# A change to a kernel

A Trainium2 kernel in Tile. Each change is traced through the code before it is run; then its result is given, and at the end why.

## The inputs

From the reference program:

~~~python
kernel_name = 'mk_prb_d2_jaxref_r8_0c3c84'
~~~

The reference program's inputs, by name, type and shape:

~~~text
L0_attn_x: float32 [8, 512, 128]
L0_attn_Q: float32 [64, 128, 16]
L0_attn_K: float32 [64, 128, 16]
L0_attn_V: float32 [64, 128, 16]
L0_attn_W: float32 [128, 64, 16]
L0_ffn_router_weight: float32 [32, 128]
L0_ffn_e_score_bias: float32 [32]
L0_ffn_gate_up_proj: float32 [32, 128, 128]
L0_ffn_down_proj: float32 [32, 128, 64]
L0_ffn_shared_gate_w: float32 [128, 128]
L0_ffn_shared_up_w: float32 [128, 128]
L0_ffn_shared_down_w: float32 [128, 128]
L1_attn_norm_w: float32 [128]
L1_attn_Wq: float32 [128, 128]
L1_attn_Wk: float32 [128, 64]
L1_attn_Wv: float32 [128, 64]
L1_attn_Wo: float32 [128, 128]
L1_attn_gate: float32 []
L1_attn_log_temperature: float32 []
L1_ffn_qweights: int32 [6, 128, 128]
L1_ffn_scales: float32 [6, 128, 8]
L1_ffn_biases: float32 [6, 128]
L1_ffn_lora_a: float32 [6, 32, 128]
L1_ffn_lora_b: float32 [6, 128, 32]
L1_ffn_ln_gamma: float32 [3, 128]
L1_ffn_ln_beta: float32 [3, 128]
~~~

## The kernel

This version passes the check below. Parts that the changes do not touch are left out, as marked.

~~~python
import math
from contextlib import ExitStack, contextmanager
import concourse.bass as bass
import concourse.tile as tile
from concourse import mybir
from concourse._compat import with_exitstack
from concourse.masks import make_causal_mask, make_identity
F32 = mybir.dt.float32
I32 = mybir.dt.int32
U32 = mybir.dt.uint32
AF = mybir.ActivationFunctionType
ALU = mybir.AluOpType
AX = mybir.AxisListType
P = 128
B, L, D = 8, 512, 128
NT = L // P
TT = B * NT
LN_EPS = 1e-5
H0, DK0 = 16, 64
NPAIR = H0 // 2
E, I_E, TOP_K = 32, 64, 6
XW = D + E
NH = 2
TH = TT // NH
NS, GS = 128, 8
NG = NS // GS
SCATTERS = 8
FIRST_SLOTS = 27
assert TH * P * TOP_K + E * (P - 1) < (NS + 1) * P
NEG_PAD = -3.0e38
TAKEN = -3.2e38
H1, KV1, DK1 = 4, 2, 32
RMS_EPS = 1e-6
L2_EPS2 = 1e-24
NBLK, GROUP, RANK = 3, 16, 32
MASKED = -1.0e30
HUGE = 3.0e38
@with_exitstack
def kernel_body(ctx: ExitStack, tc: tile.TileContext, a: dict, out: bass.AP):
    nc = tc.nc
    const = ctx.enter_context(tc.tile_pool(name="const", bufs=1))
    work = ctx.enter_context(tc.tile_pool(name="work", bufs=2))
    small = ctx.enter_context(tc.tile_pool(name="small", bufs=6))
    banks = {}
    @contextmanager
    def psum(**bufs):
        assert sum(bufs.values()) <= 8
        with tc.tile_pool(name="ps", bufs=1, space=bass.MemoryType.PSUM) as pool:
            outer, banks["pool"], banks["bufs"] = dict(banks), pool, bufs
            yield
            banks.clear()
            banks.update(outer)
    def bank(tag, name):
        return banks["pool"].tile([P, 512], F32, tag=tag, name=name, bufs=banks["bufs"][tag])
    def bank_a(name):
        return bank("a", name)
    def bank_b(name):
        return bank("b", name)
    def bank_c(name):
        return bank("c", name)
    x_b, x_in = [], a["x"].rearrange("b (t p) d -> b p t d", p=P)
    for b in range(B):
        t = const.tile([P, NT, D], F32, name=f"x_{b}", tag=f"x_{b}")
        nc.sync.dma_start(out=t, in_=x_in[b])
        x_b.append(t)
    def load(name, shape, src, dtype=F32, pool=const, eng=None):
        t = pool.tile(shape, dtype, name=f"{name}_sb", tag=f"{name}_sb", bufs=1)
        (eng or nc.scalar).dma_start(out=t, in_=src)
        return t
    layer0, layer1, token_rows = ExitStack(), ExitStack(), ExitStack()
    xp = token_rows.enter_context(tc.tile_pool(name="xe", bufs=1, side="right"))
    rows = ctx.enter_context(tc.tile_pool(name="rows", bufs=1, space=bass.MemoryType.DRAM))
    w0 = layer0.enter_context(tc.tile_pool(name="w0", bufs=1))
    wq = load("wq", [P, H0 * DK0], a["Q"], pool=w0)
    wk = load("wk", [P, H0 * DK0], a["K"], pool=w0)
    wv = load("wv", [P, H0 * DK0], a["V"], pool=w0)
    wz = load("wz", [P, NPAIR, D], a["W"].rearrange("(c p) d -> p c d", p=P), pool=w0)
    wr = load("wr", [P, E], a["router"], pool=w0)
    ebias = load("ebias", [P, E], a["ebias"].partition_broadcast(P), pool=w0)
    wsgu = load("wsgu", [P, 2, P], a["shared_gu"], pool=w0)
    wsd = load("wsd", [P, D], a["shared_down"], pool=w0)
    ident = const.tile([P, P], F32, name="ident")
    make_identity(nc, ident)
    mask = const.tile([P, L], F32, name="mask")
    nc.gpsimd.memset(mask, 0.0)
    make_causal_mask(nc, mask[:, L - P :], MASKED)
    neg_half = const.tile([P, 32], F32, name="neg_half")
    nc.gpsimd.memset(neg_half, -0.5)
    ones = w0.tile([P, P], F32, name="ones")
    nc.gpsimd.memset(ones, 1.0)
    earlier = w0.tile([P, P], F32, name="earlier")
# ... lines 92 to 95 left out
    number_i = w0.tile([P, 1], I32, name="number_i")
    nc.gpsimd.iota(number_i, pattern=[[0, 1]], base=0, channel_multiplier=1)
    number = w0.tile([P, 1], F32, name="number")
    nc.vector.tensor_copy(number, number_i)
    def inv_sqrt(dst, src, scale, eps, lower=None):
        n = src.free_size()
        t = small.tile([P, n], F32, name="isq", tag="isq")
        if lower is None:
            nc.vector.tensor_scalar(t, src, scale, eps, ALU.mult, ALU.add)
        else:
            nc.vector.tensor_scalar(t, src, scale, lower, ALU.mult, ALU.max)
        nc.gpsimd.tensor_tensor(dst, t, neg_half[:, :n], ALU.pow)
    def ln_stats(rows):
        n = len(rows)
        mv = small.tile([P, n, 2], F32, name="mv", tag="mv")
        for t, r in enumerate(rows):
            st = small.tile([P, 6], F32, name="bn", tag="bn")
            nc.vector.bn_stats(st, r)
            nc.vector.bn_aggr(mv[:, t, :], st)
        rstd = small.tile([P, n], F32, name="rstd", tag="rstd")
        inv_sqrt(rstd, mv[:, :, 1], 1.0, LN_EPS)
        return mv, rstd
    def normalised(dst, src, mv, rstd, t):
        nc.vector.tensor_scalar(
            dst, src, mv[:, t, 0:1], rstd[:, t : t + 1], ALU.subtract, ALU.mult
        )
    def transposed(dst, src, copy):
        ps = bank_b("tp")
        for t in range(NT):
            nc.tensor.transpose(ps[:, t * P : (t + 1) * P], src[:, t, :], ident)
        copy(dst, ps)
    stage = ExitStack()
    stage.enter_context(psum(b=4))
    tmp = stage.enter_context(tc.tile_pool(name="tmp", bufs=1))
    norm_w = load("norm_w", [P, 1], a["norm_w"], pool=tmp)
    wqkv_in = load("wqkv", [P, 256], a["wqkv"], pool=tmp)
    wo = load("wo", [P, D], a["wo"])
    gate = load("gate", [P, 1], a["gate"].partition_broadcast(P))
    logt = load("logt", [P, 1], a["logt"].partition_broadcast(P), pool=tmp)
    qw = load("qw", [P, 2 * NBLK, D], a["qweights"].rearrange("n o d -> o n d"), I32, pool=tmp)
    qs = load("qs", [P, 2 * NBLK, D // GROUP], a["scales"].rearrange("n o g -> o n g"), pool=tmp)
# ... lines 137 to 139 left out
    bias_col = load("bias_col", [P, 2 * NBLK], a["biases_t"])
    gamma = load("gamma", [P, NBLK], a["gamma"])
    beta = load("beta", [P, NBLK], a["beta"])
    zero = w0.tile([P, 2 * XW], F32, name="zero")
    nc.gpsimd.memset(zero, 0.0)
    xs, ys = [], []
    for h in range(NH):
        xs.append(rows.tile([NS * P, XW], F32, name=f"xs_{h}", tag=f"xs_{h}"))
        ys.append(rows.tile([NS * P, D], F32, name=f"ys_{h}", tag=f"ys_{h}"))
        flat = xs[h].rearrange("(p c r) w -> c p r w", p=P, c=NS // 32)
        for c in range(NS // 32):
            nc.scalar.dma_start(
                out=flat[c].rearrange("p (r two) w -> p r (two w)", two=2),
                in_=zero[:, None, :].to_broadcast([P, 16, 2 * XW]),
            )
    nc.vector.tensor_scalar_mul(wz, wz, 1.0 / H0)
    nc.vector.tensor_scalar_mul(wsd, wsd, 0.5)
    xe = xp.tile([P, TT, XW], F32, name="xe")
    xnT = []
    for b in range(B):
        mv, rstd = ln_stats([x_b[b][:, t, :] for t in range(NT)])
        xn = xe[:, b * NT : (b + 1) * NT, :D]
        for t in range(NT):
            normalised(xn[:, t, :], x_b[b][:, t, :], mv, rstd, t)
        xt = w0.tile([P, L], F32, name=f"xnT_{b}", tag=f"xnT_{b}")
        transposed(xt, xn, nc.scalar.copy)
        xnT.append(xt)
    slot_ids = w0.tile([1, NH * NS], I32, name="slot_ids")
    index = w0.tile([P, TT, TOP_K], U32, name="index")
    with tc.tile_pool(name="route", bufs=1) as rp:
        ex = rp.tile([P, TT, E], F32, name="ex")
        half = TT // 2
        for g in range(2):
            lg = bank_b("lg").rearrange("p (t e) -> p t e", e=E)
            for t in range(half):
                b, tb = divmod(g * half + t, NT)
                nc.tensor.matmul(
                    lg[:, t, :], lhsT=xnT[b][:, tb * P : (tb + 1) * P], rhs=wr,
                    start=True, stop=True,
                )
            mx = rp.tile([P, half], F32, name="mx", tag="mx", bufs=2)
            nc.vector.tensor_reduce(mx, lg, AX.X, ALU.max)
            nc.vector.tensor_tensor(
                ex[:, g * half : (g + 1) * half, :], lg,
# ... lines 184 to 186 left out
        rs = rp.tile([P, TT], F32, name="rs")
        nc.vector.tensor_reduce(rs, ex, AX.X, ALU.add)
        nc.vector.reciprocal(rs, rs)
        rw = rp.tile([P, TT, E], F32, name="rw")
        nc.vector.tensor_tensor(rw, ex, rs[:, :, None].to_broadcast([P, TT, E]), ALU.mult)
        cor = rp.tile([P, TT, E + 2], F32, name="cor")
# ... lines 193 to 196 left out
        top = rp.tile([P, TT, 8], F32, name="top")
        left = rp.tile([P, TT, E + 2], F32, name="left")
        for t in range(TT):
            nc.vector.max(top[:, t, :], cor[:, t, :E])
        nc.gpsimd.memset(top[:, :, TOP_K:], NEG_PAD)
        for t in range(TT):
            nc.vector.match_replace(left[:, t, :], top[:, t, :], cor[:, t, :], TAKEN)
        nc.vector.tensor_tensor(ex, left[:, :, :E], cor[:, :, :E], ALU.not_equal)
        nc.vector.tensor_tensor(rw, rw, ex, ALU.mult)
        ts = rp.tile([P, TT], F32, name="ts")
        nc.vector.tensor_reduce(ts, rw, AX.X, ALU.add)
        nc.vector.tensor_scalar_max(ts, ts, 1e-12)
        nc.vector.reciprocal(ts, ts)
        nc.vector.tensor_tensor(
            xe[:, :, D:], rw, ts[:, :, None].to_broadcast([P, TT, E]), ALU.mult
        )
        sums = ex.rearrange("p (h t) e -> p h t e", h=NH)
        for s in (1, 2, 4, 8):
            longer = rp.tile([P, NH, TH, E], F32, name="sums", tag="sums", bufs=2)
            nc.gpsimd.tensor_copy(longer[:, :, :s], sums[:, :, :s])
            nc.vector.tensor_tensor(
                longer[:, :, s:], sums[:, :, s:], sums[:, :, : TH - s], ALU.add
            )
            sums = longer
        counts = bank_b("counts")[:, : NH * E].rearrange("p (h e) -> p h e", h=NH)
        ranks = []
        for h in range(NH):
            rank = bank_b("rank")
            nc.tensor.matmul(
                rank, lhsT=earlier, rhs=ex[:, h * TH : (h + 1) * TH, :].rearrange("p t e -> p (t e)"),
                start=True, stop=False,
            )
# ... lines 229 to 236 left out
        whole = rp.tile([P, NH, E], I32, name="whole")
        nc.vector.tensor_scalar(whole, counts, float(P - 1), None, ALU.add)
        nc.vector.tensor_scalar(whole, whole, 7, None, ALU.arith_shift_right)
        slots = rp.tile([P, NH, E], F32, name="slots")
        nc.vector.tensor_copy(slots, whole)
        ends = slots
        for s in (1, 2, 4, 8, 16):
            longer = rp.tile([P, NH, E], F32, name="ends", tag="ends", bufs=2)
# ... lines 245 to 249 left out
        base = rp.tile([P, NH, E], F32, name="base")
        nc.vector.tensor_tensor(base, ends, slots, ALU.subtract)
        nc.vector.tensor_scalar(base, base, float(P), 1.0, ALU.mult, ALU.add)
        for h in range(NH):
            nc.vector.tensor_tensor(
                rw[:, h * TH : (h + 1) * TH, :], ranks[h],
                base[:, h, None, :].to_broadcast([P, TH, E]), ALU.add,
            )
        nc.vector.tensor_tensor(rw, rw, ex, ALU.mult)
        for t in range(TT):
            nc.vector.max(top[:, t, :], rw[:, t, :])
        nc.vector.tensor_scalar(index, top[:, :, :TOP_K], -1.0, None, ALU.add)
        before = rp.tile([P, NH, E], F32, name="before")
        nc.vector.tensor_tensor(
            before, number[:, None, :].to_broadcast([P, NH, E]), ends, ALU.is_ge
        )
        owner = rp.tile([P, NH], F32, name="owner")
        nc.vector.tensor_reduce(owner, before, AX.X, ALU.add)
        owner_i = rp.tile([P, NH], I32, name="owner_i")
        nc.vector.tensor_scalar(owner_i, owner, float(E - 1), None, ALU.min)
        owners = rows.tile([NH, NS], I32, name="owners")
        nc.sync.dma_start(out=owners.rearrange("h s -> s h"), in_=owner_i)
        nc.sync.dma_start(out=slot_ids, in_=owners.rearrange("(o h) s -> o (h s)", o=1))
    wqkv = const.tile([P, 256], F32, name="wqkv")
    nc.vector.tensor_scalar_mul(wqkv, wqkv_in, norm_w)
    tscale = const.tile([P, 1], F32, name="tscale")
    nc.scalar.activation(tscale, logt, AF.Exp)
    bias1 = const.tile([P, NBLK, D], F32, name="bias1")
    first_row = const.tile([P, P], F32, name="first_row")
# ... lines 279 to 284 left out
    for n in range(2 * NBLK):
        w = work.tile([P, D // GROUP, GROUP], F32, name="deq", tag="deq", bufs=2)
# ... lines 287 to 296 left out
        wt = const.tile([P, D], F32, name=f"wT_{n}", tag=f"wT_{n}")
# ... lines 298 to 300 left out
    STEPS = ((3,), (2, 0), (1,))
    N0 = B * NPAIR
    load_of = {"dve": 0.0, "act": 0.0}
    def evacuate(dst, src, n, scale=None):
        dve, act = 0.16 + n * 1.04e-3, 0.2 + n * 0.75e-3
        if load_of["dve"] + dve <= load_of["act"] + act:
            load_of["dve"] += dve
            if scale is None:
                nc.vector.tensor_copy(dst, src)
            else:
                nc.vector.tensor_scalar_mul(dst, src, scale)
        else:
            load_of["act"] += act
            if scale is None:
                nc.scalar.copy(dst, src)
            else:
                nc.scalar.mul(dst, src, scale)
    att0 = ExitStack()
    ap = att0.enter_context(tc.tile_pool(name="att0", bufs=2))
    att0.enter_context(psum(s=3, t=2, y=1, m=2))
    qk, vals, probs, pts, ssums, yts, scores = {}, {}, {}, {}, {}, {}, {}
    divided, shared = {}, {}
    def project_qk(n, which):
        b, c = divmod(n, NPAIR)
        ps = bank("m", "qk_ps")
        w = (wq, wk)[which]
        nc.tensor.matmul(
            ps, lhsT=w[:, c * P : (c + 1) * P], rhs=xnT[b], start=True, stop=True
        )
        t = ap.tile([P, L], F32, name="qkT", tag=f"qkT{which}")
        evacuate(t, ps, L, None if which else 1.0 / D)
        qk[n, which] = t
    def project_v(b, g, t):
        if t == 0:
            vals[b, g] = ap.tile([P, NT, 512], F32, name="vs", tag="vs")
        ps = bank("m", "v_ps")
        nc.tensor.matmul(
            ps, lhsT=xnT[b][:, t * P : (t + 1) * P], rhs=wv[:, g * 512 : (g + 1) * 512],
            start=True, stop=True,
        )
        evacuate(vals[b, g][:, t, :], ps, 512)
    def spans(step):
        off = 0
        for i in STEPS[step]:
            yield i, off, (i + 1) * P
            off += (i + 1) * P
    def scores_of(n, step):
        qT, kT = qk[n, 0], qk[n, 1]
        sc = [bank("s", "sc") for _ in range(2)]
        for i, off, w in spans(step):
            for j in range(2):
                r = slice(j * DK0, (j + 1) * DK0)
                nc.tensor.matmul(
                    sc[j][:, off : off + w], lhsT=qT[r, i * P : (i + 1) * P],
                    rhs=kT[r, :w], start=True, stop=True,
                )
        neg = ap.tile([P, 2, L], F32, name="neg", tag="neg")
        nmax = small.tile([P, 4], F32, name="nmax", tag="nmax")
        for k, (i, off, w) in enumerate(spans(step)):
            for j in range(2):
                nc.vector.tensor_tensor_reduce(
                    out=neg[:, j, off : off + w], in0=sc[j][:, off : off + w],
                    in1=mask[:, L - w :], scale=-1.0, scalar=HUGE, op0=ALU.add,
                    op1=ALU.min, accum_out=nmax[:, 2 * k + j : 2 * k + j + 1],
                )
                load_of["dve"] += 0.24 + w * 1.06e-3
        scores[n, step] = neg, nmax
    def exponentials(n, step):
        b, c = divmod(n, NPAIR)
        if (c, step) == (0, 0):
            ssums[b] = ap.tile([P, 2, NPAIR, NT], F32, name="ssum", tag="ssum")
        neg, nmax = scores.pop((n, step))
        pr = ap.tile([P, 2, L], F32, name="pr", tag="pr")
        for k, (i, off, w) in enumerate(spans(step)):
            for j in range(2):
                nc.scalar.activation(
                    pr[:, j, off : off + w], neg[:, j, off : off + w], AF.Exp,
                    bias=nmax[:, 2 * k + j : 2 * k + j + 1], scale=-1.0,
                    accum_out=ssums[b][:, j, c, i : i + 1],
                )
                load_of["act"] += 0.46 + w * 0.86e-3
        probs[n, step] = pr
    def transposes(n, step):
        if step == 0:
            pts[n] = ap.tile([P, 2, 4 * NT, P], F32, name="pT", tag="pT")
        pr, pt = probs.pop((n, step)), pts[n]
        blocks = 2 if step == 2 else 4
        first = STEPS[step][0]
        tp = [bank("t", "pt_ps") for _ in range(1 if step == 2 else 2)]
        for j in range(2):
            ps, at = (tp[0], j * 2) if step == 2 else (tp[j], 0)
            for k in range(blocks):
                nc.tensor.transpose(
                    ps[:, (at + k) * P : (at + k + 1) * P], pr[:, j, k * P : (k + 1) * P],
                    ident,
                )
            if step != 2:
                evacuate(
                    pt[:, j, first :: NT, :], ps.rearrange("p (k q) -> p k q", q=P), 512
                )
        if step == 2:
            evacuate(
                pt[:, :, first : first + 2 * NT : NT, :],
                tp[0].rearrange("p (j k q) -> p j k q", j=2, q=P), 512,
            )
    def values(n):
        b, c = divmod(n, NPAIR)
        pt, vs = pts.pop(n), vals[b, c // 4]
        y = bank("y", "yps")
        for k, lo, hi, i in ((0, 1, 4, 1), (0, 14, 15, 0), (1, 5, 8, 1), (2, 10, 12, 2), (3, 15, 16, 3)):
            for j in range(2):
                h = (2 * c + j) % 8
                nc.tensor.matmul(
                    y[j * DK0 : (j + 1) * DK0, i * P : (i + hi - lo) * P],
                    lhsT=vs[:, k, h * DK0 : (h + 1) * DK0],
                    rhs=pt[:, j, lo:hi, :].rearrange("p s q -> p (s q)"),
                    start=(lo == 1), stop=(k == NT - 1),
                )
        yts[n] = ap.tile([P, L], F32, name="yT", tag="yT", bufs=11)
        evacuate(yts[n], y, L)
    def divisors(b):
        rinv = ap.tile([P, 2 * NPAIR * NT], F32, name="rinv", tag="rinv")
        nc.vector.reciprocal(rinv, ssums.pop(b).rearrange("p j c i -> p (j c i)"))
        ps = bank("m", "rT_ps")
        nc.tensor.transpose(ps[: 2 * NPAIR * NT, :P], rinv, ident)
        rT = ap.tile([2 * NPAIR * NT, P], F32, name="rT", tag="rT", bufs=1)
        nc.vector.tensor_copy(rT, ps[: 2 * NPAIR * NT, :P])
        sums = rows.tile([2, NPAIR, L], F32, name=f"sums_{b}", tag=f"sums_{b}")
        nc.sync.dma_start(
            out=sums.rearrange("j c (i q) -> (j c i) q", q=P), in_=rT
        )
        for c in range(0, NPAIR, 2):
            rb = divided[b, c] = ap.tile([P, 2, L], F32, name="rb", tag="rb")
            for j in range(2):
                nc.sync.dma_start(
                    out=rb[j * DK0 : (j + 1) * DK0],
                    in_=sums[j, c : c + 2].partition_broadcast(DK0),
                )
    def divide(b, c):
        rb = divided.pop((b, c))
        for i in range(2):
            yt = yts[b * NPAIR + c + i]
            nc.vector.tensor_tensor(yt, yt, rb[:, i, :], ALU.mult)
            load_of["dve"] += 0.69
    def shared_expert(b):
        ps = [bank("m", "sgu_ps") for _ in range(2)]
        for k in range(2):
            nc.tensor.matmul(ps[k], lhsT=wsgu[:, k, :], rhs=xnT[b], start=True, stop=True)
        shared[b] = ap.tile([P, L], F32, name="hs", tag="hs", bufs=1)
        gated(shared[b], *ps)
    def gated(dst, g_ps, u_ps):
        th = ap.tile([P, L], F32, name="th", tag="th", bufs=1)
        nc.scalar.activation(th, g_ps, AF.Tanh, scale=0.5)
        nc.vector.scalar_tensor_tensor(th, th, 1.0, g_ps, ALU.add, ALU.mult)
        nc.vector.tensor_tensor(dst, th, u_ps, ALU.mult)
        load_of["act"] += 0.6
        load_of["dve"] += 1.4
    def output(b):
        z = bank("m", "z").rearrange("p (t d) -> p t d", d=D)
        hs = shared.pop(b)
        for t in range(NT):
# ... lines 462 to 468 left out
            )
        for c in range(NPAIR):
            del yts[b * NPAIR + c]
        nc.vector.tensor_tensor(x_b[b], x_b[b], z, ALU.add)
        load_of["dve"] += 0.75
    landed = [nc.alloc_semaphore(f"landed_{k}") for k in range(SCATTERS)]
    rounds = [0]
    def scatter(moves, last):
        with tc.tile_critical(no_gpsimd_drain=True):
            rounds[0] += 1
            for sem, (t, k) in zip(landed, moves, strict=True):
                nc.gpsimd.indirect_dma_start(
                    xs[t // TH], bass.IndirectOffsetOnAxis(index[:, t, k : k + 1], 0),
                    xe[:, t, :], None,
                ).then_inc(sem, 16)
            for sem in landed:
                nc.gpsimd.wait_ge(sem, 16 * rounds[0])
            if last:
                used = range(landed[0].num, landed[-1].num + 1)
                assert len(used) == len(landed)
                nc.gpsimd.dma_reset(used)
                nc.gpsimd.sem_clear(used)
    def expert_slots(h, g):
        at = g * GS * P
        xg = gp.tile([P, GS, D], F32, name="xg", tag="xg")
        nc.sync.dma_start(
            out=xg, in_=xs[h][at : at + GS * P, :D].rearrange("(s p) d -> p s d", p=P)
        )
        wg = gp.tile([P, GS, 2 * I_E], F32, name="wg", tag="wg")
        wd = gp.tile([P, GS // 2, D], F32, name="wd", tag="wd")
        wt = gp.tile([P, GS], F32, name="wt", tag="wt")
        for s in range(GS):
            at_s = h * NS + g * GS + s
            e = nc.sync.value_load(slot_ids[0:1, at_s : at_s + 1], min_val=0, max_val=E - 1)
            nc.sync.dma_start(
                out=wg[:, s, :], in_=a["gate_up"][bass.DynSlice(e, 1)].rearrange("o d f -> d (o f)")
            )
            half = slice((s % 2) * I_E, (s % 2 + 1) * I_E)
            nc.sync.dma_start(
                out=wd[half, s // 2, :],
                in_=a["down"][bass.DynSlice(e, 1)].rearrange("o i d -> i (o d)"),
            )
            nc.sync.dma_start(
                out=wt[:, s : s + 1],
                in_=xs[h][at + s * P : at + (s + 1) * P, bass.DynSlice(e + D, 1)],
            )
        yield
        xt = gp.tile([P, GS, P], F32, name="xt", tag="xt", bufs=1)
        for k in range(2):
            ps = bank("m", "xt_ps")
            for s in range(4):
                nc.tensor.transpose(ps[:, s * P : (s + 1) * P], xg[:, 4 * k + s, :], ident)
            evacuate(xt[:, 4 * k : 4 * k + 4, :].rearrange("p s q -> p (s q)"), ps, L)
            yield
        g_ps, u_ps = bank("m", "g_ps"), bank("m", "u_ps")
        for k, ps in enumerate((g_ps, u_ps)):
            for s in range(GS):
                half = slice((s % 2) * I_E, (s % 2 + 1) * I_E)
                nc.tensor.matmul(
                    ps[half, s // 2 * P : (s // 2 + 1) * P],
                    lhsT=wg[:, s, k * I_E : (k + 1) * I_E], rhs=xt[:, s, :],
                    start=(s < 2), stop=(s >= GS - 2),
                )
        hm = gp.tile([P, L], F32, name="hm", tag="hm")
        gated(hm, g_ps, u_ps)
        yield
        yg = gp.tile([P, GS, D], F32, name="yg", tag="yg", bufs=1)
        y_ps = [bank("m", "ye_ps") for _ in range(2)]
        for s in range(GS):
            half = slice((s % 2) * I_E, (s % 2 + 1) * I_E)
            nc.tensor.matmul(
                y_ps[s % 2][:, s // 2 * P : (s // 2 + 1) * P],
                lhsT=hm[half, s // 2 * P : (s // 2 + 1) * P], rhs=wd[half, s // 2, :],
                start=True, stop=True,
            )
        for j in range(2):
            nc.vector.scalar_tensor_tensor(
                yg[:, j::2, :], y_ps[j].rearrange("p (s d) -> p s d", d=D), 0.5,
                wt[:, j::2, None].to_broadcast([P, GS // 2, D]), ALU.mult, ALU.mult,
            )
            load_of["dve"] += 0.75
        nc.sync.dma_start(
            out=ys[h][at : at + GS * P].rearrange("(s p) d -> p s d", p=P), in_=yg
        )
    def gather(t, k):
        b, tb = divmod(t, NT)
        nc.gpsimd.indirect_dma_start(
            x_b[b][:, tb, :], None, ys[t // TH],
            bass.IndirectOffsetOnAxis(index[:, t, k : k + 1], 0), compute_op=ALU.add,
        )
    experts = ExitStack()
    beside = {}
    def plan(tick, place, job, *args):
        beside.setdefault((tick, place), []).append((job, args))
    def run(tick, place):
        for job, args in beside.pop((tick, place), ()):
            job(*args)
    def other(tick):
        n, k = divmod(tick, 3)
        b, c = divmod(n, NPAIR)
        if k < 2:
            if n + 1 < N0:
                project_qk(n + 1, k)
        elif c < 4:
            project_v(b, 1, c)
        elif b + 1 < B:
            project_v(b + 1, 0, c - 4)
    for b in range(B):
        end = 3 * NPAIR * (b + 1)
        plan(end - 7, 1, shared_expert, b)
        plan(end + 1, 2, divisors, b)
        for c in range(0, NPAIR, 2):
            plan(end + 5 + c // 2, 0, divide, b, c)
        plan(end + 10, 2, output, b)
    moves = [(t, k) for t in range(TT) for k in range(TOP_K)]
    sections = {
        1 + i // SCATTERS: moves[i : i + SCATTERS] for i in range(0, len(moves), SCATTERS)
    }
    for h in range(NH):
        for g in range(NG):
            first = 3 * (FIRST_SLOTS + h * NG + g)
            parts = expert_slots(h, g)
            for tick, place in ((-6, 2), (0, 0), (0, 1), (1, 0), (2, 0)):
                plan(first + tick, place, next, parts, None)
        moves = [
            (t, k) for b in range(h * B // 2, (h + 1) * B // 2) for k in range(TOP_K)
            for t in range(b * NT, (b + 1) * NT)
        ]
        for i, (t, k) in enumerate(moves):
            plan(3 * (FIRST_SLOTS + (h + 1) * NG) + 3 + i // 2, 2, gather, t, k)
    ticks = 3 * N0 + 12
    for n in range(ticks // 3):
        if n in sections:
            scatter(sections.pop(n), not sections)
            if not sections:
                token_rows.close()
                gp = experts.enter_context(tc.tile_pool(name="slots", bufs=2, side="right"))
        with tc.manual_schedule():
            if n == 0:
                for t in range(NT):
# ... lines 609 to 612 left out
            for tick in range(3 * n, 3 * n + 3):
                if tick + 1 < 3 * N0:
                    scores_of(*divmod(tick + 1, 3))
                run(tick, 0)
                if tick < 3 * N0:
                    exponentials(*divmod(tick, 3))
                if 0 < tick <= 3 * N0:
                    transposes(*divmod(tick - 1, 3))
                run(tick, 1)
                if tick < 3 * N0:
                    other(tick)
                if tick >= 4 and (tick - 4) % 3 == 0 and (tick - 4) // 3 < N0:
                    values((tick - 4) // 3)
                run(tick, 2)
    with tc.manual_schedule():
        for tick, place in sorted(beside):
            run(tick, place)
    att0.close()
    layer0.close()
    experts.close()
    xnT1 = [None] * B
    w1 = ctx.enter_context(tc.tile_pool(name="w1", bufs=1, side="right"))
    pp = layer1.enter_context(tc.tile_pool(name="prep1", bufs=1, side="right"))
    heads1, vals1, scores, probs, pts, ssums, yts = {}, {}, {}, {}, {}, {}, {}
    nqk = H1 + KV1
    def transposed1(src, name, pool, bufs=1):
        ps = bank("m", "tp")
        for t in range(NT):
            nc.tensor.transpose(ps[:, t * P : (t + 1) * P], src[:, t, :], ident)
        dst = pool.tile([P, L], F32, name=name, tag=name, bufs=bufs)
        evacuate(dst, ps, L)
        return dst
    def prepared(b):
        mv = small.tile([P, NT, 2], F32, name="mv1", tag="mv1")
        for t in range(NT):
            st = small.tile([P, 6], F32, name="bn", tag="bn")
# ... lines 649 to 651 left out
        rstd = small.tile([P, NT], F32, name="rstd1", tag="rstd1")
        inv_sqrt(rstd, mv[:, :, 1], 1.0, LN_EPS)
        yield
        xn = pp.tile([P, NT, D], F32, name="xn1", tag="xn1", bufs=2)
# ... lines 656 to 661 left out
        ms = small.tile([P, NT], F32, name="ms", tag="ms")
        nc.vector.tensor_tensor(ms, mv[:, :, 1], rstd, ALU.mult)
        nc.vector.tensor_tensor(ms, ms, rstd, ALU.mult)
        rms = small.tile([P, NT], F32, name="rms", tag="rms")
        inv_sqrt(rms, ms, 1.0, RMS_EPS)
        yield
        xt = xnT1[b] = transposed1(xn, f"xnT1_{b}", w1)
        nc.gpsimd.tensor_tensor(x_b[b], x_b[b], xn, ALU.add)
        yield
        qkv = pp.tile([P, NT, 256], F32, name="qkv", tag="qkv", bufs=4)
# ... lines 672 to 685 left out
        sq = pp.tile([P, NT, nqk * DK1], F32, name="sqk", tag="sqk")
# ... lines 687 to 690 left out
        s2 = small.tile([P, NT, nqk], F32, name="s2", tag="s2")
# ... lines 692 to 695 left out
        rn = small.tile([P, NT, nqk], F32, name="rn", tag="rn")
# ... lines 697 to 703 left out
        qn = pp.tile([P, NT, H1, DK1], F32, name="qn", tag="qn")
# ... lines 705 to 707 left out
        kn = pp.tile([P, NT, H1, DK1], F32, name="kn", tag="kn")
# ... lines 709 to 719 left out
    PARTS = 8
    with (
        tc.tile_pool(name="att1", bufs=2) as ap,
        psum(s=4, t=2, m=2),
        tc.manual_schedule(),
    ):
        def scores_of(b, step):
# ... lines 727 to 735 left out
            neg = ap.tile([P, H1, L], F32, name="neg", tag="neg")
            nmax = small.tile([P, 2 * H1], F32, name="nmax", tag="nmax")
# ... lines 738 to 746 left out
        def exponentials(b, step):
            if step == 0:
                ssums[b] = ap.tile([P, NT, H1], F32, name="ssum", tag="ssum")
            neg, nmax = scores.pop((b, step))
            pr = ap.tile([P, H1, L], F32, name="pr", tag="pr")
# ... lines 752 to 760 left out
        def transposes(b, step):
            if step == 0:
                pts[b] = ap.tile([P, H1, 4 * NT, P], F32, name="pT", tag="pT")
            pr, pt = probs.pop((b, step)), pts[b]
            blocks = 2 if step == 2 else 4
            first = STEPS[step][0]
            for h in range(0, H1, 4 // blocks):
                ps = bank("t", "pt_ps")
                for k in range(4):
                    j, kt = divmod(k, blocks)
                    nc.tensor.transpose(
                        ps[:, k * P : (k + 1) * P], pr[:, h + j, kt * P : (kt + 1) * P], ident
                    )
                if step == 2:
                    evacuate(
                        pt[:, h : h + 2, first : first + 2 * NT : NT, :],
                        ps.rearrange("p (j k q) -> p j k q", j=2, q=P), 512,
                    )
                else:
                    evacuate(
                        pt[:, h, first :: NT, :], ps.rearrange("p (k q) -> p k q", q=P), 512
                    )
        def values(b):
            pt, qkv = pts.pop(b), vals1.pop(b)
            rinv = small.tile([P, NT, H1], F32, name="rinv", tag="rinv")
            nc.vector.reciprocal(rinv, ssums.pop(b))
            wide = ap.tile([P, NT, H1, DK1], F32, name="wide", tag="wide", bufs=1)
            nc.gpsimd.tensor_copy(wide, rinv[:, :, :, None].to_broadcast([P, NT, H1, DK1]))
            y = bank("m", "y1_ps")
            for k, lo, hi, i in ((0, 1, 4, 1), (0, 14, 15, 0), (1, 5, 8, 1), (2, 10, 12, 2), (3, 15, 16, 3)):
                for h in range(H1):
                    c0 = (nqk + h * KV1 // H1) * DK1
                    nc.tensor.matmul(
                        y[h * DK1 : (h + 1) * DK1, i * P : (i + hi - lo) * P],
                        lhsT=qkv[:, k, c0 : c0 + DK1],
                        rhs=pt[:, h, lo:hi, :].rearrange("p s q -> p (s q)"),
                        start=(lo == 1), stop=(k == NT - 1),
                    )
            rT = transposed1(wide.rearrange("p t h d -> p t (h d)"), "rT1", ap)
            yT = ap.tile([P, L], F32, name="yT1", tag="yT1")
            nc.vector.tensor_tensor(yT, y, rT, ALU.mult)
            load_of["dve"] += 0.69
            yts[b] = yT
        def output(b):
            yT = yts.pop(b)
            z = bank("m", "z1").rearrange("p (t d) -> p t d", d=D)
            for t in range(NT):
                nc.tensor.matmul(
                    z[:, t, :], lhsT=yT[:, t * P : (t + 1) * P], rhs=wo, start=True, stop=True
                )
            nc.vector.scalar_tensor_tensor(x_b[b], z, gate, x_b[b], ALU.mult, ALU.add)
            load_of["dve"] += 0.75
        slots = {}
# ... lines 814 to 817 left out
        def advance(slot):
            for b in slots.pop(slot, ()):
                next(ahead[b], None)
# ... lines 821 to 823 left out
        for tick in range(3 * B + 3):
# ... lines 825 to 843 left out
    with (
        tc.tile_pool(name="ffn1", bufs=3) as fp,
        psum(y=3, t=3, o=2),
        tc.manual_schedule(),
    ):
        hidden = dict(enumerate(xnT1))
        state = {}
        def linear(n, b):
# ... lines 852 to 863 left out
            nmr = small.tile([P, NT], F32, name="nmr", tag="nmr")
# ... lines 865 to 869 left out
        def norm(n, b):
            yv, mv, rstd, nmr = state[n, b]
            yn = fp.tile([P, NT, D], F32, name="yn", tag="yn")
# ... lines 873 to 883 left out
        def gelu(n, b):
            yn = state[n, b]
            ps = bank("t", "yn_ps")
            for t in range(NT):
                nc.tensor.transpose(ps[:, t * P : (t + 1) * P], yn[:, t, :], ident)
            gT = fp.tile([P, L], F32, name="gT", tag="gT")
            nc.scalar.activation(
                gT, ps, AF.Gelu, bias=beta[:, n : n + 1], scale=gamma[:, n : n + 1]
            )
            load_of["act"] += 0.8
            state[n, b] = gT
        def summed(n, b):
            o_ps = bank("o", "o_ps")
            nc.tensor.matmul(o_ps, lhsT=wT[2 * n + 1], rhs=state.pop((n, b)), start=True, stop=True)
            hN = fp.tile([P, L], F32, name="hN", tag="hN", bufs=B + 2)
            nc.vector.scalar_tensor_tensor(
                hN, o_ps, bias_col[:, 2 * n + 1 : 2 * n + 2], hidden[b], ALU.add, ALU.add
            )
            load_of["dve"] += 0.7
            hidden[b] = hN
        def stored(b):
            ps = bank("t", "fin")
            for t in range(NT):
                nc.tensor.transpose(
                    ps[:, t * P : (t + 1) * P], hidden[b][:, t * P : (t + 1) * P], ident
                )
            o = fp.tile([P, NT, D], F32, name="o", tag="o")
            nc.vector.tensor_tensor(
                o.rearrange("p t d -> p (t d)"), ps, x_b[b].rearrange("p t d -> p (t d)"), ALU.add
            )
            load_of["dve"] += 0.7
            nc.sync.dma_start(out=out_t[b], in_=o)
        items = [(n, b) for n in range(NBLK) for b in range(B)]
        parts = (linear, norm, gelu, summed)
        for tick in range(len(items) + 4):
# ... lines 919 to 923 left out
def kernel(**inputs):
    import numpy as np
    import concourse.bacc as bacc
    from concourse.bass_utils import run_bass_kernel_spmd
    i = {k: np.asarray(v) for k, v in inputs.items()}
    gu = i["L0_ffn_gate_up_proj"].reshape(E, 2, I_E, D)
    laid = {
        "x": i["L0_attn_x"],
        "Q": i["L0_attn_Q"].transpose(1, 2, 0).reshape(D, -1),
        "K": i["L0_attn_K"].transpose(1, 2, 0).reshape(D, -1),
        "V": i["L0_attn_V"].transpose(1, 2, 0).reshape(D, -1),
        "W": i["L0_attn_W"].transpose(2, 1, 0).reshape(-1, D),
        "router": i["L0_ffn_router_weight"].T,
        "ebias": i["L0_ffn_e_score_bias"],
        "gate_up": gu.transpose(0, 3, 1, 2).reshape(E, D, 2 * I_E),
        "down": i["L0_ffn_down_proj"].transpose(0, 2, 1),
        "shared_gu": np.stack([i["L0_ffn_shared_gate_w"].T, i["L0_ffn_shared_up_w"].T], 1),
        "shared_down": i["L0_ffn_shared_down_w"].T,
        "norm_w": i["L1_attn_norm_w"].reshape(D, 1),
        "wqkv": np.concatenate([i["L1_attn_Wq"], i["L1_attn_Wk"], i["L1_attn_Wv"]], 1),
        "wo": i["L1_attn_Wo"],
        "gate": i["L1_attn_gate"].reshape(1),
        "logt": i["L1_attn_log_temperature"].reshape(1),
        "qweights": i["L1_ffn_qweights"],
        "scales": i["L1_ffn_scales"],
# ... lines 949 to 957 left out
    for name, v in laid.items():
        v = np.ascontiguousarray(v)
        arrays[f"in_{name}"] = v
        args[name] = nc.dram_tensor(
            f"in_{name}", v.shape, mybir.dt.from_np(v.dtype), kind="ExternalInput"
        ).ap()
    out = nc.dram_tensor("out_0", (B, L, D), F32, kind="ExternalOutput").ap()
# ... lines 965 to 969 left out
~~~

## The check

Each version is built for the chip and then run in the instruction-level simulator with its race detector on. The run must end, and the outputs must be finite and agree with the reference within bounds. A version can fail by a data race, a semaphore race, a deadlock, NaN or inf, wrong values, a read of memory that it has not written, or a refusal by the build. The simulator fills memory that was never written with NaN and refuses most reads of bytes that still belong to an earlier tile. Tile gives a tile its slot at its first write; tiles of one tag take their slots in the order in which the code first writes them, while other ready work may be reordered; a deadlock over slots is found when the kernel is built.

## Change 1, to the kernel above

~~~diff
--- before.py
+++ after.py
@@ -24,8 +24,8 @@
 TH = TT // NH
 NS, GS = 128, 8
 NG = NS // GS
-SCATTERS = 8
-FIRST_SLOTS = 27
+SCATTERS = 12
+FIRST_SLOTS = (16, 32)
 assert TH * P * TOP_K + E * (P - 1) < (NS + 1) * P
 NEG_PAD = -3.0e38
 TAKEN = -3.2e38
@@ -67,8 +67,12 @@
         t = pool.tile(shape, dtype, name=f"{name}_sb", tag=f"{name}_sb", bufs=1)
         (eng or nc.scalar).dma_start(out=t, in_=src)
         return t
-    layer0, layer1, token_rows = ExitStack(), ExitStack(), ExitStack()
-    xp = token_rows.enter_context(tc.tile_pool(name="xe", bufs=1, side="right"))
+    layer0, layer1 = ExitStack(), ExitStack()
+    token_rows = [ExitStack(), ExitStack()]
+    xps = [
+        s.enter_context(tc.tile_pool(name=f"xe_{h}", bufs=1, side="right"))
+        for s, h in zip(token_rows, reversed(range(NH)))
+    ]
     rows = ctx.enter_context(tc.tile_pool(name="rows", bufs=1, space=bass.MemoryType.DRAM))
     w0 = layer0.enter_context(tc.tile_pool(name="w0", bufs=1))
     wq = load("wq", [P, H0 * DK0], a["Q"], pool=w0)
@@ -140,30 +144,37 @@
     bias_col = load("bias_col", [P, 2 * NBLK], a["biases_t"])
     gamma = load("gamma", [P, NBLK], a["gamma"])
     beta = load("beta", [P, NBLK], a["beta"])
-    zero = w0.tile([P, 2 * XW], F32, name="zero")
+    zero = w0.tile([P, D], F32, name="zero")
     nc.gpsimd.memset(zero, 0.0)
     xs, ys = [], []
     for h in range(NH):
         xs.append(rows.tile([NS * P, XW], F32, name=f"xs_{h}", tag=f"xs_{h}"))
         ys.append(rows.tile([NS * P, D], F32, name=f"ys_{h}", tag=f"ys_{h}"))
-        flat = xs[h].rearrange("(p c r) w -> c p r w", p=P, c=NS // 32)
-        for c in range(NS // 32):
-            nc.scalar.dma_start(
-                out=flat[c].rearrange("p (r two) w -> p r (two w)", two=2),
-                in_=zero[:, None, :].to_broadcast([P, 16, 2 * XW]),
-            )
+    def clear(h, parts):
+        v = xs[h].rearrange("(c p r) w -> c p r w", p=P, r=16)
+        for c in parts:
+            nc.sync.dma_start(
+                out=v[c, :, :, :D], in_=zero[:, None, :].to_broadcast([P, 16, D])
+            )
+    for h in range(NH):
+        clear(h, range(NS // 16))
     nc.vector.tensor_scalar_mul(wz, wz, 1.0 / H0)
     nc.vector.tensor_scalar_mul(wsd, wsd, 0.5)
-    xe = xp.tile([P, TT, XW], F32, name="xe")
+    xe = [
+        xp.tile([P, TH, XW], F32, name=f"xe_{h}", tag=f"xe_{h}")
+        for h, xp in enumerate(reversed(xps))
+    ]
     xnT = []
     for b in range(B):
         mv, rstd = ln_stats([x_b[b][:, t, :] for t in range(NT)])
-        xn = xe[:, b * NT : (b + 1) * NT, :D]
+        h, t0 = divmod(b * NT, TH)
+        xn = xe[h][:, t0 : t0 + NT, :D]
         for t in range(NT):
             normalised(xn[:, t, :], x_b[b][:, t, :], mv, rstd, t)
         xt = w0.tile([P, L], F32, name=f"xnT_{b}", tag=f"xnT_{b}")
         transposed(xt, xn, nc.scalar.copy)
         xnT.append(xt)
+    slot_rows = rows.tile([NH, NS, E], F32, name="slot_rows")
     slot_ids = w0.tile([1, NH * NS], I32, name="slot_ids")
     index = w0.tile([P, TT, TOP_K], U32, name="index")
     with tc.tile_pool(name="route", bufs=1) as rp:
@@ -207,9 +218,11 @@
         nc.vector.tensor_reduce(ts, rw, AX.X, ALU.add)
         nc.vector.tensor_scalar_max(ts, ts, 1e-12)
         nc.vector.reciprocal(ts, ts)
-        nc.vector.tensor_tensor(
-            xe[:, :, D:], rw, ts[:, :, None].to_broadcast([P, TT, E]), ALU.mult
-        )
+        for h in range(NH):
+            ht = slice(h * TH, (h + 1) * TH)
+            nc.vector.tensor_tensor(
+                xe[h][:, :, D:], rw[:, ht, :], ts[:, ht, None].to_broadcast([P, TH, E]), ALU.mult
+            )
         sums = ex.rearrange("p (h t) e -> p h t e", h=NH)
         for s in (1, 2, 4, 8):
             longer = rp.tile([P, NH, TH, E], F32, name="sums", tag="sums", bufs=2)
@@ -267,6 +280,14 @@
         nc.vector.tensor_reduce(owner, before, AX.X, ALU.add)
         owner_i = rp.tile([P, NH], I32, name="owner_i")
         nc.vector.tensor_scalar(owner_i, owner, float(E - 1), None, ALU.min)
+        chosen = rp.tile([P, NH, E], F32, name="chosen")
+        nc.vector.tensor_scalar(
+            chosen[:, :, :1], before[:, :, :1], -1.0, 1.0, ALU.mult, ALU.add
+        )
+        nc.vector.tensor_tensor(
+            chosen[:, :, 1:], before[:, :, : E - 1], before[:, :, 1:], ALU.subtract
+        )
+        nc.sync.dma_start(out=slot_rows.rearrange("h s e -> s h e"), in_=chosen)
         owners = rows.tile([NH, NS], I32, name="owners")
         nc.sync.dma_start(out=owners.rearrange("h s -> s h"), in_=owner_i)
         nc.sync.dma_start(out=slot_ids, in_=owners.rearrange("(o h) s -> o (h s)", o=1))
@@ -354,7 +375,7 @@
                     sc[j][:, off : off + w], lhsT=qT[r, i * P : (i + 1) * P],
                     rhs=kT[r, :w], start=True, stop=True,
                 )
-        neg = ap.tile([P, 2, L], F32, name="neg", tag="neg")
+        neg = ap.tile([P, 2, L], F32, name="neg", tag="neg", bufs=3)
         nmax = small.tile([P, 4], F32, name="nmax", tag="nmax")
         for k, (i, off, w) in enumerate(spans(step)):
             for j in range(2):
@@ -370,16 +391,15 @@
         if (c, step) == (0, 0):
             ssums[b] = ap.tile([P, 2, NPAIR, NT], F32, name="ssum", tag="ssum")
         neg, nmax = scores.pop((n, step))
-        pr = ap.tile([P, 2, L], F32, name="pr", tag="pr")
         for k, (i, off, w) in enumerate(spans(step)):
             for j in range(2):
                 nc.scalar.activation(
-                    pr[:, j, off : off + w], neg[:, j, off : off + w], AF.Exp,
+                    neg[:, j, off : off + w], neg[:, j, off : off + w], AF.Exp,
                     bias=nmax[:, 2 * k + j : 2 * k + j + 1], scale=-1.0,
                     accum_out=ssums[b][:, j, c, i : i + 1],
                 )
                 load_of["act"] += 0.46 + w * 0.86e-3
-        probs[n, step] = pr
+        probs[n, step] = neg
     def transposes(n, step):
         if step == 0:
             pts[n] = ap.tile([P, 2, 4 * NT, P], F32, name="pT", tag="pT")
@@ -425,23 +445,21 @@
         nc.tensor.transpose(ps[: 2 * NPAIR * NT, :P], rinv, ident)
         rT = ap.tile([2 * NPAIR * NT, P], F32, name="rT", tag="rT", bufs=1)
         nc.vector.tensor_copy(rT, ps[: 2 * NPAIR * NT, :P])
-        sums = rows.tile([2, NPAIR, L], F32, name=f"sums_{b}", tag=f"sums_{b}")
-        nc.sync.dma_start(
+        sums = divided[b] = rows.tile([2, NPAIR, L], F32, name=f"sums_{b}", tag=f"sums_{b}")
+        nc.scalar.dma_start(
             out=sums.rearrange("j c (i q) -> (j c i) q", q=P), in_=rT
         )
-        for c in range(0, NPAIR, 2):
-            rb = divided[b, c] = ap.tile([P, 2, L], F32, name="rb", tag="rb")
-            for j in range(2):
-                nc.sync.dma_start(
-                    out=rb[j * DK0 : (j + 1) * DK0],
-                    in_=sums[j, c : c + 2].partition_broadcast(DK0),
-                )
+    def spread(b, c):
+        rb = divided[b, c] = ap.tile([P, L], F32, name="rb", tag="rb")
+        for j in range(2):
+            nc.scalar.dma_start(
+                out=rb[j * DK0 : (j + 1) * DK0],
+                in_=divided[b][j, c].partition_broadcast(DK0),
+            )
     def divide(b, c):
-        rb = divided.pop((b, c))
-        for i in range(2):
-            yt = yts[b * NPAIR + c + i]
-            nc.vector.tensor_tensor(yt, yt, rb[:, i, :], ALU.mult)
-            load_of["dve"] += 0.69
+        yt = yts[b * NPAIR + c]
+        nc.vector.tensor_tensor(yt, yt, divided.pop((b, c)), ALU.mult)
+        load_of["dve"] += 0.69
     def shared_expert(b):
         ps = [bank("m", "sgu_ps") for _ in range(2)]
         for k in range(2):
@@ -479,7 +497,7 @@
             for sem, (t, k) in zip(landed, moves, strict=True):
                 nc.gpsimd.indirect_dma_start(
                     xs[t // TH], bass.IndirectOffsetOnAxis(index[:, t, k : k + 1], 0),
-                    xe[:, t, :], None,
+                    xe[t // TH][:, t % TH, :], None,
                 ).then_inc(sem, 16)
             for sem in landed:
                 nc.gpsimd.wait_ge(sem, 16 * rounds[0])
@@ -489,44 +507,53 @@
                 nc.gpsimd.dma_reset(used)
                 nc.gpsimd.sem_clear(used)
     def expert_slots(h, g):
-        at = g * GS * P
-        xg = gp.tile([P, GS, D], F32, name="xg", tag="xg")
+        at, four = g * GS * P, GS // 2
+        xg, wx = [], []
+        oh = gp.tile([P, GS, E], F32, name="oh", tag="oh")
         nc.sync.dma_start(
-            out=xg, in_=xs[h][at : at + GS * P, :D].rearrange("(s p) d -> p s d", p=P)
-        )
-        wg = gp.tile([P, GS, 2 * I_E], F32, name="wg", tag="wg")
-        wd = gp.tile([P, GS // 2, D], F32, name="wd", tag="wd")
-        wt = gp.tile([P, GS], F32, name="wt", tag="wt")
-        for s in range(GS):
-            at_s = h * NS + g * GS + s
-            e = nc.sync.value_load(slot_ids[0:1, at_s : at_s + 1], min_val=0, max_val=E - 1)
+            out=oh.rearrange("p s e -> p (s e)"),
+            in_=slot_rows[h, g * GS : (g + 1) * GS]
+            .rearrange("s e -> (s e)").partition_broadcast(P),
+        )
+        for k in range(2):
+            t = gp.tile([P, four, XW], F32, name="xg", tag="xg")
             nc.sync.dma_start(
-                out=wg[:, s, :], in_=a["gate_up"][bass.DynSlice(e, 1)].rearrange("o d f -> d (o f)")
-            )
-            half = slice((s % 2) * I_E, (s % 2 + 1) * I_E)
-            nc.sync.dma_start(
-                out=wd[half, s // 2, :],
-                in_=a["down"][bass.DynSlice(e, 1)].rearrange("o i d -> i (o d)"),
-            )
-            nc.sync.dma_start(
-                out=wt[:, s : s + 1],
-                in_=xs[h][at + s * P : at + (s + 1) * P, bass.DynSlice(e + D, 1)],
-            )
-        yield
+                out=t,
+                in_=xs[h][at + k * four * P : at + (k + 1) * four * P].rearrange(
+                    "(s p) w -> p s w", p=P
+                ),
+            )
+            xg.append(t)
+        for k in range(2):
+            t = gp.tile([P, four, 2 * I_E + D], F32, name="wx", tag="wx", bufs=3)
+            for s in range(four):
+                at_s = h * NS + g * GS + k * four + s
+                e = nc.sync.value_load(slot_ids[0:1, at_s : at_s + 1], min_val=0, max_val=E - 1)
+                nc.sync.dma_start(
+                    out=t[:, s, :],
+                    in_=a["experts"][bass.DynSlice(e, 1)].rearrange("o d f -> d (o f)"),
+                )
+            wx.append(t)
+            yield
         xt = gp.tile([P, GS, P], F32, name="xt", tag="xt", bufs=1)
         for k in range(2):
             ps = bank("m", "xt_ps")
-            for s in range(4):
-                nc.tensor.transpose(ps[:, s * P : (s + 1) * P], xg[:, 4 * k + s, :], ident)
-            evacuate(xt[:, 4 * k : 4 * k + 4, :].rearrange("p s q -> p (s q)"), ps, L)
-            yield
+            for s in range(four):
+                nc.tensor.transpose(ps[:, s * P : (s + 1) * P], xg[k][:, s, :D], ident)
+            evacuate(xt[:, four * k : four * (k + 1), :].rearrange("p s q -> p (s q)"), ps, L)
+            mine = oh[:, four * k : four * (k + 1), :]
+            nc.vector.tensor_tensor(mine, mine, xg[k][:, :, D:], ALU.mult)
+        wt = gp.tile([P, GS], F32, name="wt", tag="wt")
+        nc.vector.tensor_reduce(wt, oh, AX.X, ALU.add)
+        load_of["dve"] += 0.95
+        yield
         g_ps, u_ps = bank("m", "g_ps"), bank("m", "u_ps")
         for k, ps in enumerate((g_ps, u_ps)):
             for s in range(GS):
                 half = slice((s % 2) * I_E, (s % 2 + 1) * I_E)
                 nc.tensor.matmul(
                     ps[half, s // 2 * P : (s // 2 + 1) * P],
-                    lhsT=wg[:, s, k * I_E : (k + 1) * I_E], rhs=xt[:, s, :],
+                    lhsT=wx[s // four][:, s % four, k * I_E : (k + 1) * I_E], rhs=xt[:, s, :],
                     start=(s < 2), stop=(s >= GS - 2),
                 )
         hm = gp.tile([P, L], F32, name="hm", tag="hm")
@@ -538,7 +565,8 @@
             half = slice((s % 2) * I_E, (s % 2 + 1) * I_E)
             nc.tensor.matmul(
                 y_ps[s % 2][:, s // 2 * P : (s // 2 + 1) * P],
-                lhsT=hm[half, s // 2 * P : (s // 2 + 1) * P], rhs=wd[half, s // 2, :],
+                lhsT=hm[half, s // 2 * P : (s // 2 + 1) * P],
+                rhs=wx[s // four][half, s % four, 2 * I_E :],
                 start=True, stop=True,
             )
         for j in range(2):
@@ -576,33 +604,31 @@
     for b in range(B):
         end = 3 * NPAIR * (b + 1)
         plan(end - 7, 1, shared_expert, b)
-        plan(end + 1, 2, divisors, b)
-        for c in range(0, NPAIR, 2):
-            plan(end + 5 + c // 2, 0, divide, b, c)
-        plan(end + 10, 2, output, b)
+        plan(end + 1, 3, divisors, b)
+        for c in range(NPAIR):
+            plan(end + 3 + c, 1, spread, b, c)
+            plan(end + 4 + c, 1, divide, b, c)
+        plan(end + 12, 3, output, b)
     moves = [(t, k) for t in range(TT) for k in range(TOP_K)]
-    sections = {
-        1 + i // SCATTERS: moves[i : i + SCATTERS] for i in range(0, len(moves), SCATTERS)
-    }
+    sections = [moves[i : i + SCATTERS] for i in range(0, len(moves), SCATTERS)]
     for h in range(NH):
         for g in range(NG):
-            first = 3 * (FIRST_SLOTS + h * NG + g)
+            first = 3 * (FIRST_SLOTS[h] + g)
             parts = expert_slots(h, g)
-            for tick, place in ((-6, 2), (0, 0), (0, 1), (1, 0), (2, 0)):
+            for tick, place in ((-2, 3), (-1, 1), (0, 1), (1, 2), (2, 0)):
                 plan(first + tick, place, next, parts, None)
         moves = [
             (t, k) for b in range(h * B // 2, (h + 1) * B // 2) for k in range(TOP_K)
             for t in range(b * NT, (b + 1) * NT)
         ]
         for i, (t, k) in enumerate(moves):
-            plan(3 * (FIRST_SLOTS + (h + 1) * NG) + 3 + i // 2, 2, gather, t, k)
-    ticks = 3 * N0 + 12
-    for n in range(ticks // 3):
-        if n in sections:
-            scatter(sections.pop(n), not sections)
-            if not sections:
-                token_rows.close()
-                gp = experts.enter_context(tc.tile_pool(name="slots", bufs=2, side="right"))
+            plan(3 * (FIRST_SLOTS[h] + NG) + 3 + i // 2, 3, gather, t, k)
+    for n in range(N0 + 5):
+        if 0 < n <= len(sections):
+            scatter(sections[n - 1], n == len(sections))
+        if n == 13:
+            token_rows[1].close()
+            gp = experts.enter_context(tc.tile_pool(name="slots", bufs=2, side="right"))
         with tc.manual_schedule():
             if n == 0:
                 for t in range(NT):
@@ -624,12 +650,14 @@
                 if tick >= 4 and (tick - 4) % 3 == 0 and (tick - 4) // 3 < N0:
                     values((tick - 4) // 3)
                 run(tick, 2)
+                run(tick, 3)
     with tc.manual_schedule():
         for tick, place in sorted(beside):
             run(tick, place)
     att0.close()
     layer0.close()
     experts.close()
+    token_rows[0].close()
     xnT1 = [None] * B
     w1 = ctx.enter_context(tc.tile_pool(name="w1", bufs=1, side="right"))
     pp = layer1.enter_context(tc.tile_pool(name="prep1", bufs=1, side="right"))
@@ -935,8 +963,13 @@
         "W": i["L0_attn_W"].transpose(2, 1, 0).reshape(-1, D),
         "router": i["L0_ffn_router_weight"].T,
         "ebias": i["L0_ffn_e_score_bias"],
-        "gate_up": gu.transpose(0, 3, 1, 2).reshape(E, D, 2 * I_E),
-        "down": i["L0_ffn_down_proj"].transpose(0, 2, 1),
+        "experts": np.concatenate(
+            [
+                gu.transpose(0, 3, 1, 2).reshape(E, D, 2 * I_E),
+                np.tile(i["L0_ffn_down_proj"].transpose(0, 2, 1), (1, 2, 1)),
+            ],
+            2,
+        ),
         "shared_gu": np.stack([i["L0_ffn_shared_gate_w"].T, i["L0_ffn_shared_up_w"].T], 1),
         "shared_down": i["L0_ffn_shared_down_w"].T,
         "norm_w": i["L1_attn_norm_w"].reshape(D, 1),
~~~

### Trace

1. Hunks in order.
- Constants: `SCATTERS` 12, `FIRST_SLOTS` (16, 32).
- `xe` becomes two right-side pools, `xe_1` entered first, then `xe_0`.
- `zero` shrinks to [P, 128]; `clear` writes `v[c, :, :, :D]` of `xs` on sync.
- Normalisation and routing weights go to `xe[h]`; new DRAM tile `slot_rows` [2, 128, 32], written from `chosen`.
- `neg` gets bufs=3, `pr` goes, Exp is in place.
- `divisors` stores `sums`; `spread` loads `rb` [P, 512] per pair; `divide` works per pair.
- `scatter` reads `xe[t // TH][:, t % TH, :]`.
- `expert_slots`: tags `oh`, `xg` (two tiles), `wx` bufs=3, `wt` by one-hot.
- The plan moves; pools close at n == 13 and after the loop; host array `experts` replaces two.

2. Pools for `xe`. `xps` is [xe_1 pool, xe_0 pool]; the reversed enumeration gives h=0 the `xe_0` pool. `token_rows[1]` therefore holds `xe_0`. There are 32·6 = 192 moves, so 16 sections at n = 1..16. The first 96 moves (t < 16) end at n = 8, before `token_rows[1].close()` at n = 13. `xe_1` is read through n = 16 and closed last, below `slots` on the right side. The pops are in stack order.

3. Space, in bytes per partition, at the attention peak.
- Slots: `oh` 2·1024, `xg` 2·2560, `wx` 3·4096, `xt` 4096, `wt` 64, `hm` 4096, `yg` 4096 = 31808; with `xe_1` (16·160·4 = 10240) 42048. The old slots were 32832, so growth is 9216.
- att0 loses `pr` 8192 and half of `rb` 4096, and gains 4096 for `neg`: minus 8192. `zero` falls from 1280 to 512: minus 768. Net growth is 256.
- Total: const about 25888, w0 about 37952, att0 8192+16384+12288+512+32768+22528+512+512+4096+2048+2048 = 101888, right 42048, `work` from 1024, `small` 3840: about 212600. The SBUF page of the Trainium skill gives about 208 KiB usable, about 212,800. It fits by roughly 200, so a small build risk stays.

4. Scatter semaphores. 12 are allocated, each DMA increments its own by 16, and `wait_ge(sem, 16 * rounds[0])` covers each. 192 divides by 12, so `strict=True` holds in every round. `last` is true at n = 16 only. Can two DMAs share a count? No: each round waits for all twelve before the next.

5. Three `neg` slots. At tick T, `scores_of` writes T+1, Exp rewrites T in place over the same span, and the transposes read T-1. That is exactly three live tiles, and the tile for T+2 is written only after `transposes(T-1)` has been issued. Step 2 writes columns 0..255 and `blocks = 2` reads just those.

6. `yT` has 11 slots. Block b's eight tiles live until `output` at end+12, place 3. The next block's `values` come at end+4, end+7, end+10 and end+13. Eight plus three is eleven before the output, so end+13 gets a freed slot. For `rb`, at tick end+4+c the divide of c was planned ahead of the spread of c+1, so two slots suffice. `output` follows the last divide at end+11.

7. Generator timing. Five nexts meet four yields plus the end, with None as default. First group: first = 48, loading at tick 46 (n = 15), after `gp` exists and after the last `xs[0]` scatter at n = 8. For half 1, tick 94 is n = 31, after n = 16. `wx`: group g holds two slots; g+1's first tile takes the third at first+1; its second comes at first+2 place 1, after g's last read at first+2 place 0. No cyclic wait arises. `xg` of g is last read at first+0 place 1, and g+1 reloads at first+1 place 3.

8. Gathers. Half 0's stores end at tick 95 and its gathers start at 99; half 1's end at tick 3·47+2 = 143 and its gathers start at 147. 96 moves at two per tick end by 194. Each `x_b` accumulation is tracked against `output`'s add, which commutes.

9. Expert operands. `np.tile` over axis 1 puts `down` on partitions 0..63 and 64..127, so `rhs=wx[...][half, s % four, 2 * I_E :]` starts at the same partition as `hm[half, ...]`. `chosen` is before[e-1] - before[e], with 1 - before[0] for e = 0: a one-hot of the owner, all zero in slots past the last end. Real rows get the right weight.

10. Who writes `xs[:, D:]`? `clear` covers c = 0..7, p = 0..127, r = 0..15, all 16384 rows, but only columns 0..127. The former DMA wrote `2 * XW` wide, every column. Columns 128..159 now get data only from `scatter`, i.e. for 12288 rows per half. The other 4096 rows of each half are padding whose weight columns nobody writes.

11. Who reads them? `xg` loads `xs[h][at + ...]` with all 160 columns, padding included. Does the zero in `oh` mask them? `tensor_tensor(mine, mine, xg[k][:, :, D:], ALU.mult)` gives 0·NaN = NaN, as the fill of unwritten memory is NaN. `tensor_reduce` makes `wt` NaN on those rows, then `yg` and the rows of `ys`. With 12288 assignments in 16384 rows, padding exists whatever the routing.

12. Does it reach the output? Transposes read only `:D`, zeroed for padding, so no NaN is mixed across rows. `gather` indexes only assigned rows of `ys`. The final values should stay finite; the NaN arises on the way, in VectorE results. Before, these rows held zeros, so no such value appeared.

13. Weighing. Orders, slots and semaphores close; space is tight but appears to fit. The certain fault is the uncleared weight columns of padding rows: they enter through the `xg` DMA and become NaN in the `mine` product at the first expert group with padding. The forecast is NaN on the way, with a pass possible if only the outputs are examined, and a report as an unwritten read as the nearest alternative.

Verdict before the run: it produces NaN or inf (chance of passing: 32 in 100).

### Result

The version produced NaN or inf.

~~~text
NonfiniteError: xs_0_162 has 5856 nan elements, 7.1484375%
~~~

## Trying a fix

Steps 10 and 11 name it. The message's 81920 elements are one `xg` load of 512 rows by 160 columns from `xs_0`; 5856 is 183 padding rows times 32 uncleared columns. The repair must zero columns `D:` in every row before the scatters; `zero` can stay narrow.

~~~diff
--- before.py
+++ after.py
@@ -157,4 +157,7 @@
                 out=v[c, :, :, :D], in_=zero[:, None, :].to_broadcast([P, 16, D])
             )
+            nc.sync.dma_start(
+                out=v[c, :, :, D:], in_=zero[:, None, :E].to_broadcast([P, 16, E])
+            )
     for h in range(NH):
         clear(h, range(NS // 16))
~~~

The two clears together write all 160 columns of all 16384 rows in both halves, so the padding weights are zero and the `mine` product stays finite. SBUF use is unchanged. The patch adds 16 sync DMAs ahead of the scatters, over columns disjoint from the first clears. What remains is a fault in the moved plan, the three `neg` slots or the late pool closing that the NaN hid; the traced orders hold, so a pass is likely. Chance of passing: 85 in 100.

The patched version passed the check.

The run confirms that zeroing columns 128 to 159 in a second DMA is enough; the patched version was not run on a chip. The patch cures the unwritten read and costs 16 more DMAs. "must zero columns `D:` in every row" is too strong: `scatter` overwrites the assigned rows, so only padding rows need it. The `xg` load and its product are another place to mend.

## Why change 1 failed

The deciding rule comes from the check's statement: memory that was never written holds NaN; here, as the message shows, the run reports it where the `xg` load reads the bytes, so the zero in `oh` comes too late.

Before the change the clear wrote rows at full width with `2 * XW`. Besides that, `xg` took only `:D`, and `wt` one expert column.

On a chip the stale bytes would come in through `xg` and could affect only `mine`, `wt`, `yg` and `ys` of padding rows. The transposes read `:D`, and `gather` indexes assigned rows only, so by the code only the checker objects (not run).

The trace in hindsight. The forecast was right. Steps 10 and 11 decided it, and hold in what they say of the unwritten columns and of the `xg` load that reads them; the NaN in `mine`, `wt`, `yg` and `ys` of step 11 was never formed.

Step 12 is false in "the NaN arises on the way, in VectorE results": the message finds it already in `xs_0`, before any product. Step 13 repeats this with "become NaN in the `mine` product".

The tick counts of steps 6 to 8 and the row counts of step 10 recompute as written. Step 3's doubt is settled: the patched version, with `zero` still at 512 bytes, was built and passed, so the space suffices.

To carry over. When a change narrows a clearing write or widens a load of the same DRAM rows, check that every column loaded is written even in rows that no scatter fills. A later multiplication by zero does not remove NaN.
